# Token-routed gated FFN, then top-2 mixture-of-experts FFN, both with layernorm

A Trainium2 kernel in raw Bass, and a series of changes to it. Each change is traced through the code, then its result is given.

The kernel pushes 1024 tokens through two blocks in 38 steps: 8 weight chunks for each half of 512 tokens in the first block, then 11 for each half in the second. In every step the tensor engine forms the `up` products in the `z` banks, the scalar engine takes the silu, gpsimd (first block) or the vector engine (second block) multiplies by the per-token gate, and `down` accumulates into the half's two `y` banks two steps later. Weights, tokens and activations are split into high and low float32r parts, and three matmuls per product recover precision. Layernorm, token transposes, routing scores and gate transposes of a later half run mostly between the steps of an earlier one, and the transposes and scores borrow `y` banks. Each engine has its own program, and hand-counted semaphores order everything between them.

## The reference

~~~python
import numpy as np
import jax
import jax.numpy as jnp
def _softmax(x, axis=-1):
    return jax.nn.softmax(x, axis=axis)
def _gelu(x):
    return jax.nn.gelu(x, approximate=True)
def _silu(x):
    return jax.nn.silu(x)
def _sigmoid(x):
    return jax.nn.sigmoid(x)
def _layernorm(x, axis=-1, eps=1e-05):
    m = jnp.mean(x, axis=axis, keepdims=True)
    v = jnp.var(x, axis=axis, keepdims=True)
    return (x - m) / jnp.sqrt(v + eps)
def _scatter_add(tgt, idx, src, axis=0):
    return tgt.at[idx].add(src)
def _segment_sum(src, seg, n):
    return jax.ops.segment_sum(src, seg, n)
kernel_name = 'mk_xattn_ffn_d1_seqx_r8_4048bf'
def setup_inputs(seed: int=0):
    np.random.seed(seed)
    _w = jnp.asarray
    def _rec_inputs():
        import jax
        import jax.numpy as jnp
        _rk = jax.random.key(seed)
        x = -0.000125 + 0.9999 * jax.random.normal(jax.random.fold_in(_rk, 1), (4, 256, 256), jnp.float32)
        _lenS = 256 - jax.random.randint(jax.random.fold_in(_rk, 7), (4,), 0, max(1, 256 // 4) + 1, jnp.int32)
        _lenS2 = 256 - jax.random.randint(jax.random.fold_in(_rk, 8), (4,), 0, max(1, 256 // 4) + 1, jnp.int32)
        itok_BxS_13_99985 = jax.random.randint(jax.random.fold_in(_rk, 11), (4, 256), 13, 99986, jnp.int32)
        _ctx_2048P = jax.random.normal(jax.random.fold_in(_rk, 12), (4, 16, 256), jnp.float32)
        _ctx_2048c = jax.random.dirichlet(jax.random.fold_in(_rk, 512), 0.3 * jnp.ones((16,), jnp.float32), (4, 256))
        _ctx_2048t = jnp.einsum('bsk,bkd->bsd', _ctx_2048c, _ctx_2048P)
        _ctx_2048t = _ctx_2048t * jax.lax.rsqrt(jnp.mean(jnp.square(_ctx_2048t)) + 1e-12) * 0.953939
        ctx_2048 = 6.82029e-06 + 0.0200006 * (_ctx_2048t + 0.3 * jax.random.normal(jax.random.fold_in(_rk, 612), (4, 256, 256), jnp.float32))
        return (x, itok_BxS_13_99985, ctx_2048)
    x, itok_BxS_13_99985, ctx_2048 = _rec_inputs()
    def _L0_xattn_setup():
        import jax, jax.numpy as jnp
        import numpy as np
        B, S, D = (4, 512, 256)
        E = 4
        F = 1024 // E
        VOCAB = 12500
        key = jax.random.key(seed)
        k1, k2, k3, k4, k5 = jax.random.split(key, 5)
        hidden_states = jax.random.normal(k1, (B, S, D), dtype=jnp.float32)
        token_ids = jax.random.randint(k2, (B, S), 0, VOCAB, dtype=jnp.int64)
        Wg = jax.random.normal(k3, (E, F, D), dtype=jnp.float32) * 0.02
        Wu = jax.random.normal(k4, (E, F, D), dtype=jnp.float32) * 0.02
        Wd = jax.random.normal(k5, (E, D, F), dtype=jnp.float32) * 0.02
        return {'hidden_states': hidden_states, 'token_ids': token_ids, 'Wg': Wg, 'Wu': Wu, 'Wd': Wd}
    _L0_xattn_all = _L0_xattn_setup()
    _L0_xattn_in = {k: v for k, v in _L0_xattn_all.items() if k in ()}
    del _L0_xattn_all
    def _L0_ffn_setup():
        import jax, jax.numpy as jnp
        import numpy as np
        TOP_K = 2
        key = jax.random.key(seed)
        ks = jax.random.split(key, 5)
        B, T, D, E, H = (4, 256, 256, 8, 176)
        s = 1.0 / np.sqrt(D)
        sh = 1.0 / np.sqrt(H)
        return {'x': jax.random.normal(ks[0], (B, T, D), dtype=jnp.float32), 'Wg': jax.random.normal(ks[1], (E, D), dtype=jnp.float32) * s, 'W1': jax.random.normal(ks[2], (E, H, D), dtype=jnp.float32) * s, 'W2': jax.random.normal(ks[3], (E, H, D), dtype=jnp.float32) * s, 'W3': jax.random.normal(ks[4], (E, D, H), dtype=jnp.float32) * sh}
    _L0_ffn_all = _L0_ffn_setup()
    _L0_ffn_in = {k: v for k, v in _L0_ffn_all.items() if k in ('Wg', 'W1', 'W2', 'W3')}
    del _L0_ffn_all
    return {'x': x, 'itok_BxS_13_99985': itok_BxS_13_99985, 'ctx_2048': ctx_2048, 'L0_ffn_Wg': _L0_ffn_in['Wg'], 'L0_ffn_W1': _L0_ffn_in['W1'], 'L0_ffn_W2': _L0_ffn_in['W2'], 'L0_ffn_W3': _L0_ffn_in['W3']}
def reference(x, itok_BxS_13_99985, ctx_2048, L0_ffn_Wg, L0_ffn_W1, L0_ffn_W2, L0_ffn_W3):
    import jax
    import jax.numpy as jnp
    def _L0_xattn_ref(hidden_states, token_ids, Wg, Wu, Wd):
        import jax, jax.numpy as jnp
        import numpy as np
        B, S, D = (4, 512, 256)
        E = 4
        F = 1024 // E
        VOCAB = 12500
        tokens_per_expert = VOCAB // E
        tid = jnp.clip(token_ids, 0, VOCAB - 1)
        expert_ids = jnp.minimum(tid // tokens_per_expert, E - 1)
        out = jnp.zeros_like(hidden_states)
        for e in range(E):
            g = jax.nn.silu(jnp.einsum('bsd,fd->bsf', hidden_states, Wg[e]))
            u = jnp.einsum('bsd,fd->bsf', hidden_states, Wu[e])
            y = jnp.einsum('bsf,df->bsd', g * u, Wd[e])
            out = jnp.where((expert_ids == e)[..., None], y, out)
        return out
    def _L0_ffn_ref(x, Wg, W1, W2, W3):
        import jax, jax.numpy as jnp
        import numpy as np
        TOP_K = 2
        E = Wg.shape[0]
        scores = jnp.einsum('btd,ed->bte', x, Wg)
        topk_s, topk_i = jax.lax.top_k(scores, TOP_K)
        probs = jax.nn.softmax(topk_s, axis=-1)
        onehot = (topk_i[..., None] == jnp.arange(E)).astype(x.dtype)
        w = jnp.einsum('btk,btke->bte', probs, onehot)
        y = jnp.zeros_like(x)
        for e in range(E):
            h = jax.nn.silu(jnp.einsum('btd,hd->bth', x, W1[e])) * jnp.einsum('btd,hd->bth', x, W2[e])
            y = y + w[..., e:e + 1] * jnp.einsum('bth,dh->btd', h, W3[e])
        return y
    x = x + _L0_xattn_ref(_layernorm(x, axis=-1), itok_BxS_13_99985, ctx_2048, ctx_2048, ctx_2048)
    x = x + _L0_ffn_ref(_layernorm(x, axis=-1), L0_ffn_Wg, L0_ffn_W1, L0_ffn_W2, L0_ffn_W3)
    return x
_drawn_inputs = setup_inputs
def setup_inputs(seed=0):
    import zlib
    import numpy as np
    out = dict(_drawn_inputs(seed))
    spreads = {}
    factors = {}
    for name, (base, spread) in spreads.items():
        noise = np.random.default_rng([zlib.crc32(name.encode()), seed]).standard_normal(out[name].shape)
        drawn = base * np.exp(spread * noise) if base else spread * noise
        out[name] = jnp.asarray(drawn.astype(out[name].dtype))
    for name, factor in factors.items():
        out[name] = (out[name] * factor).astype(out[name].dtype)
    return out
~~~

## The kernel

This version passes the check below.

~~~python
from contextlib import ExitStack
import concourse.bass as bass
from concourse import mybir
from concourse.alu_op_type import AluOpType as ALU
F32 = mybir.dt.float32
F32R = mybir.dt.float32r
I32 = mybir.dt.int32
U32 = mybir.dt.uint32
ACT = mybir.ActivationFunctionType
P = 128
TOKENS, D = 1024, 256
TILES = TOKENS // P
HALF_TILES = TILES // 2
HALF = HALF_TILES * P
KD = D // P
VOCAB, EXPERTS1, FF1 = 12500, 4, 256
EXPERTS2, FF2 = 8, 176
CHUNKS = (EXPERTS1 * FF1 // P, EXPERTS2 * FF2 // P)
ROWS = (P // EXPERTS1, P // EXPERTS2)
UPS = (1, 2)
UP_COLS = tuple(n * KD * P for n in UPS)
PIECE = tuple(n + D for n in UP_COLS)
LAG = 2
EPS = 1e-5
RING = 8
WARM = (4, 4)
RSQRT_SEED = 0x5F3759DF - 0x400000 - 2**31
NEWTON_STEPS = 3
PER_EXPERT = VOCAB // EXPERTS1
STEPS = [(b, h, c) for b in range(2) for h in range(2) for c in range(CHUNKS[b])]
FIRST = {(b, h): STEPS.index((b, h, 0)) for b in range(2) for h in range(2)}
LAST = {(b, h): FIRST[b, h] + CHUNKS[b] - 1 for b in range(2) for h in range(2)}
NSTEPS = len(STEPS)
SPLIT_AT = {q: (0, q + 2) for q in range(CHUNKS[0] - 2)}
SPLIT_AT |= {FIRST[0, 1] + 2 * c: (1, c) for c in range(4)}
SPLIT_AT |= {FIRST[1, 0] + c - 4: (1, c) for c in range(4, CHUNKS[1])}
C_IDENT, C_IOTA = 0, P
CONSTS = P + EXPERTS2
def ffn_moe(nc, x, token_ids, weights1, weights2, router, consts, out):
    x_v = x.rearrange("(p t) d -> p t d", t=TILES)
    out_v = out.rearrange("(p t) d -> p t d", t=TILES)
    ctx = ExitStack()
    with ctx:
        def sb(name, shape, dt=F32):
            return ctx.enter_context(nc.sbuf_tensor(name, shape, dt))
        def sem(name):
            return ctx.enter_context(nc.semaphore(name))
        x_sb = sb("x_sb", [P, TILES, D])
        x2_sb = sb("x2_sb", [P, TILES, D])
        norm = sb("norm", [P, HALF_TILES, D])
        out_sb = x_sb
        ids_sb = sb("ids_sb", [P, TILES], I32)
        consts_sb = sb("consts_sb", [P, CONSTS])
        router_raw = sb("router_raw", [P, KD, EXPERTS2])
        router_hl = sb("router_hl", [P, KD, 2, EXPERTS2], F32R)
        raw = sb("raw", [P, RING, PIECE[1]])
        w_hi = (sb("w_hi1", [P, CHUNKS[0], PIECE[0]], F32R), sb("w_hi2", [P, CHUNKS[1], PIECE[1]], F32R))
        w_lo = (sb("w_lo1", [P, CHUNKS[0], PIECE[0]], F32R), sb("w_lo2", [P, CHUNKS[1], PIECE[1]], F32R))
        hT_hi = sb("hT_hi", [P, 2, KD, HALF], F32R)
        hT_lo = sb("hT_lo", [P, 2, KD, HALF], F32R)
        gate = sb("gate", [P, 2, HALF])
        gate_rows = sb("gate_rows", [P, TILES, P])
        silu = sb("silu", [P, 2, HALF])
        gated = sb("gated", [P, 2, HALF])
        act = sb("act", [P, 2, HALF])
        act_hi = sb("act_hi", [P, 2, HALF], F32R)
        act_lo = sb("act_lo", [P, 2, HALF], F32R)
        reached = sb("reached", [P, EXPERTS1 + 1, TILES])
        one_hot = sb("one_hot", [P, EXPERTS1, TILES])
        stats = sb("stats", [P, TILES, 6])
        mv = sb("mv", [P, HALF_TILES, 2])
        var = sb("var", [P, HALF_TILES])
        seed = sb("seed", [P, HALF_TILES], I32)
        rstd = sb("rstd", [P, HALF_TILES])
        newton = sb("newton", [P, HALF_TILES])
        score_part = sb("score_part", [P, HALF_TILES, EXPERTS2])
        score = sb("score", [P, HALF_TILES, EXPERTS2])
        top = sb("top", [P, HALF_TILES, 8])
        top_i = sb("top_i", [P, HALF_TILES, 8], U32)
        gap = sb("gap", [P, HALF_TILES])
        th = sb("th", [P, HALF_TILES])
        prob = sb("prob", [P, 2, HALF_TILES])
        pick = sb("pick", [P, 2, HALF_TILES, EXPERTS2])
        w_tok = sb("w_tok", [P, HALF_TILES, EXPERTS2])
        z = [ctx.enter_context(nc.psum_tensor(f"z{i}", [P, HALF], F32)) for i in range(4)]
        y = [[ctx.enter_context(nc.psum_tensor(f"y{h}{i}", [P, 2 * D], F32)) for i in range(2)] for h in range(2)]
        x_in = [sem(f"x_in{i}") for i in range(TILES // 2)]
        ids_in, consts_in, router_in = sem("ids_in"), sem("consts_in"), sem("router_in")
        w_in = [[sem(f"w_in{b}_{c}") for c in range(CHUNKS[b])] for b in range(2)]
        w_hi_done, w_lo_pool, w_lo_vector = sem("w_hi_done"), sem("w_lo_pool"), sem("w_lo_vector")
        router_split = sem("router_split")
        pool_chain, dve_chain = sem("pool_chain"), sem("dve_chain")
        gate_rows_done = sem("gate_rows_done")
        gate_T, gate_done = sem("gate_T"), sem("gate_done")
        norm_done, norm_T, hT_hi_done, hT_lo_done = sem("norm_done"), sem("norm_T"), sem("hT_hi_done"), sem("hT_lo_done")
        scored, gap_done, th_done = sem("scored"), sem("gap_done"), sem("th_done")
        up_done, silu_done, gated_done, act_done = sem("up_done"), sem("silu_done"), sem("gated_done"), sem("act_done")
        act_hi_done, act_lo_done, down_done = sem("act_hi_done"), sem("act_lo_done"), sem("down_done")
        y_read, out_ready, stored = sem("y_read"), sem("out_ready"), sem("stored")
        block = ctx.enter_context(nc.Block())
        ident = consts_sb[:, C_IDENT:C_IDENT + P]
        iota = consts_sb[:, C_IOTA:C_IOTA + EXPERTS2]
        def piece_no(b, c):
            return b * CHUNKS[0] + c + 1
        def lo_by_vector(b, c):
            return b == 0 and c % 2 == 1
        def wait_lo(engine, b, c):
            if lo_by_vector(b, c):
                engine.wait_ge(w_lo_vector, c // 2 + 1)
            elif b == 0:
                engine.wait_ge(w_lo_pool, c // 2 + 1)
            else:
                engine.wait_ge(w_lo_pool, CHUNKS[0] // 2 + c + 1)
        def raw_piece(b, c):
            return raw[:, (piece_no(b, c) - 1) % RING, 0:PIECE[b]]
        def ln_no(b, h):
            return 2 * b + h
        def gate_bank(b, h):
            return y[1][h] if b == 0 else y[h][0]
        def tiles_of(h):
            return range(h * HALF_TILES, (h + 1) * HALF_TILES)
        @block.sync
        def _(sp):
            def load_piece(b, c):
                if piece_no(b, c) > RING:
                    n = piece_no(b, c) - RING - 1
                    wait_lo(sp, *((0, n) if n < CHUNKS[0] else (1, n - CHUNKS[0])))
                sp.dma_start(raw_piece(b, c), (weights1, weights2)[b][:, c, :]).then_inc(w_in[b][c], 16)
            def load_x(i):
                sp.dma_start(x_sb[:, 2 * i:2 * i + 2, :], x_v[:, 2 * i:2 * i + 2, :]).then_inc(x_in[i], 16)
            load_x(0)
            load_x(1)
            sp.dma_start(consts_sb[:], consts).then_inc(consts_in, 16)
            sp.dma_start(ids_sb[:], token_ids).then_inc(ids_in, 16)
            for c in range(3):
                load_piece(0, c)
            load_x(2)
            load_x(3)
            for c in range(3, CHUNKS[0]):
                load_piece(0, c)
            sp.dma_start(router_raw[:], router).then_inc(router_in, 16)
            for c in range(CHUNKS[1]):
                load_piece(1, c)
            for n in range(4):
                sp.wait_ge(out_ready, n + 1)
                sp.dma_start(out_v[:, 2 * n:2 * n + 2, :], out_sb[:, 2 * n:2 * n + 2, :]).then_inc(stored, 16)
            sp.wait_ge(stored, 64)
        @block.gpsimd
        def _(pool):
            def weight_lo(b, c):
                pool.wait_ge(w_hi_done, piece_no(b, c))
                nc.gpsimd.tensor_tensor(w_lo[b][:, c, :], raw_piece(b, c), w_hi[b][:, c, :].bitcast(F32),
                                        ALU.subtract).then_inc(w_lo_pool, 1)
            nc.gpsimd.memset(reached[:, 0, :], 1.0).then_inc(pool_chain, 1)
            nc.gpsimd.memset(reached[:, EXPERTS1, :], 0.0).then_inc(pool_chain, 1)
            pool.wait_ge(ids_in, 16)
            for e in range(1, EXPERTS1):
                nc.gpsimd.tensor_scalar(reached[:, e, :], ids_sb[:], float(e * PER_EXPERT), None, ALU.is_ge)\
                    .then_inc(pool_chain, 1)
            pool.wait_ge(pool_chain, EXPERTS1 + 1)
            nc.gpsimd.tensor_tensor(one_hot[:], reached[:, 0:EXPERTS1, :], reached[:, 1:, :], ALU.subtract)\
                .then_inc(pool_chain, 1)
            weight_lo(0, 0)
            pool.wait_ge(pool_chain, EXPERTS1 + 2)
            for h in range(2):
                t0 = h * HALF_TILES
                rows = gate_rows[:, t0:t0 + HALF_TILES, :].rearrange("p t (e r) -> p t e r", r=ROWS[0])
                picks = one_hot[:, :, t0:t0 + HALF_TILES].rearrange("p e t -> p t e").unsqueeze(3)
                nc.gpsimd.tensor_copy(rows, picks.to_broadcast([P, HALF_TILES, EXPERTS1, ROWS[0]]))\
                    .then_inc(gate_rows_done, 1)
            for q, (b, h, c) in enumerate(STEPS):
                if b == 0:
                    pool.wait_ge(silu_done, q + 1)
                    if q >= 2:
                        pool.wait_ge(act_done, q - 1)
                    if c == 0:
                        pool.wait_ge(gate_done, ln_no(b, h) + 1)
                    nc.gpsimd.tensor_tensor(gated[:, q % 2, :], silu[:, q % 2, :], gate[:, h, :], ALU.mult)\
                        .then_inc(gated_done, 1)
                if q in SPLIT_AT and not lo_by_vector(*SPLIT_AT[q]):
                    weight_lo(*SPLIT_AT[q])
        @block.scalar
        def _(act_e):
            def weight_hi(b, c):
                act_e.wait_ge(w_in[b][c], 16)
                nc.scalar.copy(w_hi[b][:, c, :], raw_piece(b, c)).then_inc(w_hi_done, 1)
            def tokens_hi(b, h):
                for k in range(KD):
                    act_e.wait_ge(norm_T, KD * ln_no(b, h) + k + 1)
                    if b == 1 and k == 0:
                        act_e.wait_ge(up_done, LAST[0, h] + 1)
                    nc.scalar.copy(hT_hi[:, h, k, :], y[h][k][:]).then_inc(hT_hi_done, 1)
            def gates_out(b, h):
                act_e.wait_ge(gate_T, ln_no(b, h) + 1)
                if b == 1:
                    act_e.wait_ge(gated_done, LAST[0, h] + 1)
                nc.scalar.copy(gate[:, h, :], gate_bank(b, h)[:]).then_inc(gate_done, 1)
            def round_act(q):
                act_e.wait_ge(act_done, q + 1)
                if q >= 2:
                    act_e.wait_ge(down_done, q - 1)
                nc.scalar.copy(act_hi[:, q % 2, :], act[:, q % 2, :]).then_inc(act_hi_done, 1)
            nc.scalar.preload_act_table(ACT.Silu)
            weight_hi(0, 0)
            weight_hi(0, 1)
            tokens_hi(0, 0)
            gates_out(0, 0)
            gates_out(0, 1)
            for q, (b, h, c) in enumerate(STEPS):
                act_e.wait_ge(up_done, q + 1)
                if q >= 2:
                    act_e.wait_ge(act_done, q - 1)
                nc.scalar.activation(silu[:, q % 2, :], z[2 * (q % 2)][:], ACT.Silu).then_inc(silu_done, 1)
                if q >= 1:
                    round_act(q - 1)
                if (b, h, c) == (0, 0, 3):
                    act_e.wait_ge(router_in, 16)
                    nc.scalar.copy(router_hl[:, :, 0, :], router_raw[:]).then_inc(router_split, 1)
                if (b, h, c) == (0, 0, 4):
                    tokens_hi(0, 1)
                for hh in range(2):
                    q0 = LAST[0, hh] + 1
                    if q == q0 + 5:
                        tokens_hi(1, hh)
                    if q == q0 + 6:
                        act_e.wait_ge(gap_done, hh + 1)
                        nc.scalar.activation(th[:], gap[:], ACT.Tanh, scale=0.5).then_inc(th_done, 1)
                    if q == q0 + 8:
                        gates_out(1, hh)
                if q in SPLIT_AT:
                    weight_hi(*SPLIT_AT[q])
            round_act(NSTEPS - 1)
        @block.vector
        def _(dve):
            chain = [0]
            def link(ins):
                chain[0] += 1
                ins.then_inc(dve_chain, 1)
                dve.wait_ge(dve_chain, chain[0])
            def statistics(h, src):
                tiles = tiles_of(h)
                for t in tiles:
                    if src is x_sb and t % 2 == 0:
                        dve.wait_ge(x_in[t // 2], 16)
                    last = nc.vector.bn_stats(stats[:, t, :], src[:, t, :])
                link(last)
                for i, t in enumerate(tiles):
                    last = nc.vector.bn_aggr(mv[:, i, :], stats[:, t, :])
                link(last)
            def inverse_deviation():
                link(nc.vector.tensor_scalar(var[:], mv[:, :, 1], EPS, 0.5, ALU.add, ALU.mult))
                link(nc.vector.tensor_scalar(seed[:], var[:].bitcast(I32), 1, None, ALU.logical_shift_right))
                link(nc.vector.tensor_scalar(rstd[:].bitcast(I32), seed[:], -1.0, float(RSQRT_SEED), ALU.mult, ALU.add))
                for _ in range(NEWTON_STEPS):
                    link(nc.vector.tensor_tensor(newton[:], rstd[:], rstd[:], ALU.mult))
                    link(nc.vector.tensor_tensor(newton[:], newton[:], var[:], ALU.mult))
                    link(nc.vector.scalar_tensor_tensor(rstd[:], newton[:], 1.5, rstd[:], ALU.subtract, ALU.mult))
            def normalise(b, h, src):
                if ln_no(b, h):
                    dve.wait_ge(norm_T, KD * ln_no(b, h))
                for i, t in enumerate(tiles_of(h)):
                    nc.vector.tensor_scalar(norm[:, i, :], src[:, t, :], mv[:, i, 0:1], rstd[:, i:i + 1],
                                            ALU.subtract, ALU.mult).then_inc(norm_done, 1)
            def tokens_lo(b, h):
                for k in range(KD):
                    dve.wait_ge(hT_hi_done, KD * ln_no(b, h) + k + 1)
                    nc.vector.tensor_tensor(hT_lo[:, h, k, :], y[h][k][:], hT_hi[:, h, k, :].bitcast(F32),
                                            ALU.subtract).then_inc(hT_lo_done, 1)
            def add_block(b, h, src, dst, done):
                dve.wait_ge(down_done, LAST[b, h] + 1)
                for i in range(2):
                    t = h * HALF_TILES + 2 * i
                    ins = nc.vector.tensor_tensor(dst[:, t:t + 2, :].rearrange("p t d -> p (t d)"), y[h][i][:],
                                                  src[:, t:t + 2, :].rearrange("p t d -> p (t d)"), ALU.add)
                    ins.then_inc(done, 1)
            def best_two(h):
                dve.wait_ge(scored, h + 1)
                sc = y[h][0][:, 0:HALF_TILES * 2 * EXPERTS2].rearrange("p (t a e) -> p t a e", a=2, e=EXPERTS2)
                link(nc.vector.tensor_copy(score_part[:], sc[:, :, 1, :]))
                link(nc.vector.tensor_tensor(score[:], sc[:, :, 0, :], score_part[:], ALU.add))
                for i in range(HALF_TILES):
                    last = nc.vector.max(top[:, i, :], score[:, i, :])
                link(last)
                for i in range(HALF_TILES):
                    last = nc.vector.max_index(top_i[:, i, :], top[:, i, :], score[:, i, :])
                link(last)
                nc.vector.tensor_tensor(gap[:], top[:, :, 1], top[:, :, 0], ALU.subtract).then_inc(gap_done, 1)
                for j in range(2):
                    last = nc.vector.tensor_tensor(
                        pick[:, j, :, :], iota.unsqueeze(1).to_broadcast([P, HALF_TILES, EXPERTS2]),
                        top_i[:, :, j:j + 1].to_broadcast([P, HALF_TILES, EXPERTS2]), ALU.is_equal)
                link(last)
            def softmax_gates(h):
                dve.wait_ge(th_done, h + 1)
                for j, s in enumerate((-0.5, 0.5)):
                    last = nc.vector.tensor_scalar(prob[:, j, :], th[:], s, 0.5, ALU.mult, ALU.add)
                link(last)
                for j in range(2):
                    last = nc.vector.tensor_tensor(
                        pick[:, j, :, :], pick[:, j, :, :],
                        prob[:, j, :].unsqueeze(2).to_broadcast([P, HALF_TILES, EXPERTS2]), ALU.mult)
                link(last)
                link(nc.vector.tensor_tensor(w_tok[:], pick[:, 0, :, :], pick[:, 1, :, :], ALU.add))
                for i, t in enumerate(tiles_of(h)):
                    nc.vector.tensor_copy(gate_rows[:, t, :].rearrange("p (e r) -> p e r", r=ROWS[1]),
                                          w_tok[:, i, :].unsqueeze(2).to_broadcast([P, EXPERTS2, ROWS[1]]))\
                        .then_inc(gate_rows_done, 1)
            def act_low(q):
                dve.wait_ge(act_hi_done, q + 1)
                if q >= 2:
                    dve.wait_ge(down_done, q - 1)
                nc.vector.tensor_tensor(act_lo[:, q % 2, :], act[:, q % 2, :], act_hi[:, q % 2, :].bitcast(F32),
                                        ALU.subtract).then_inc(act_lo_done, 1)
            def weight_lo(b, c):
                dve.wait_ge(w_hi_done, piece_no(b, c))
                nc.vector.tensor_tensor(w_lo[b][:, c, :], raw_piece(b, c), w_hi[b][:, c, :].bitcast(F32),
                                        ALU.subtract).then_inc(w_lo_vector, 1)
            statistics(0, x_sb)
            inverse_deviation()
            normalise(0, 0, x_sb)
            tokens_lo(0, 0)
            weight_lo(0, 1)
            for q, (b, h, c) in enumerate(STEPS):
                if b == 1:
                    dve.wait_ge(up_done, q + 1)
                    if c == 0:
                        dve.wait_ge(gate_done, ln_no(b, h) + 1)
                    nc.vector.tensor_tensor(gated[:, q % 2, :], gate[:, h, :], z[2 * (q % 2) + 1][:], ALU.mult)\
                        .then_inc(gated_done, 1)
                if q >= 1:
                    act_low(q - 1)
                dve.wait_ge(gated_done, q + 1)
                if b == 0:
                    nc.vector.tensor_tensor(act[:, q % 2, :], gated[:, q % 2, :], z[2 * (q % 2)][:], ALU.mult)\
                        .then_inc(act_done, 1)
                else:
                    dve.wait_ge(silu_done, q + 1)
                    nc.vector.tensor_tensor(act[:, q % 2, :], gated[:, q % 2, :], silu[:, q % 2, :], ALU.mult)\
                        .then_inc(act_done, 1)
                if q in SPLIT_AT and lo_by_vector(*SPLIT_AT[q]):
                    weight_lo(*SPLIT_AT[q])
                if q == 3:
                    dve.wait_ge(router_split, 1)
                    nc.vector.tensor_tensor(router_hl[:, :, 1, :], router_raw[:], router_hl[:, :, 0, :].bitcast(F32),
                                            ALU.subtract).then_inc(router_split, 1)
                if q == 1:
                    statistics(1, x_sb)
                if q == 2:
                    inverse_deviation()
                if q == 3:
                    normalise(0, 1, x_sb)
                if q == 4:
                    tokens_lo(0, 1)
                for hh in range(2):
                    q0 = LAST[0, hh] + 1
                    if q == q0 + 2:
                        add_block(0, hh, x_sb, x2_sb, y_read)
                    if q == q0 + 3:
                        dve.wait_ge(y_read, 2 * hh + 2)
                        statistics(hh, x2_sb)
                    if q == q0 + 4:
                        inverse_deviation()
                        normalise(1, hh, x2_sb)
                    if q == q0 + 5:
                        tokens_lo(1, hh)
                    if q == q0 + 6:
                        best_two(hh)
                    if q == q0 + 7:
                        softmax_gates(hh)
                if q == LAST[1, 0] + 3:
                    add_block(1, 0, x2_sb, out_sb, out_ready)
            act_low(NSTEPS - 1)
            add_block(1, 1, x2_sb, out_sb, out_ready)
        @block.tensor
        def _(pe):
            def transpose_gates(b, h, bank):
                for i, t in enumerate(tiles_of(h)):
                    pe.wait_ge(gate_rows_done, h + 1 if b == 0 else 2 + t + 1)
                    last = nc.tensor.transpose(bank[:, i * P:(i + 1) * P], gate_rows[:, t, :], ident)
                last.then_inc(gate_T, 1)
            def transpose_tokens(b, h):
                for k in range(KD):
                    for i in range(HALF_TILES):
                        pe.wait_ge(norm_done, HALF_TILES * ln_no(b, h) + i + 1)
                        last = nc.tensor.transpose(y[h][k][:, i * P:(i + 1) * P], norm[:, i, k * P:(k + 1) * P], ident)
                    last.then_inc(norm_T, 1)
            def route_scores(h):
                pe.wait_ge(hT_lo_done, KD * ln_no(1, h) + KD)
                pe.wait_ge(router_split, 2)
                for i in range(HALF_TILES):
                    cols = slice(i * P, (i + 1) * P)
                    o = y[h][0][:, i * 2 * EXPERTS2:(i + 1) * 2 * EXPERTS2]
                    for j, k in enumerate((0, 1)):
                        if k == KD - 1:
                            for kk in range(KD):
                                nc.tensor.matmul(o[:, 0:EXPERTS2], hT_lo[:, h, kk, cols], router_hl[:, kk, 0, :],
                                                 start=False, stop=False)
                        last = nc.tensor.matmul(o, hT_hi[:, h, k, cols],
                                                router_hl[:, k, :, :].rearrange("p a e -> p (a e)"),
                                                start=(k == 0), stop=(k == KD - 1))
                last.then_inc(scored, 1)
            def up(q):
                b, h, c = STEPS[q]
                wait_lo(pe, b, c)
                if c == 0:
                    pe.wait_ge(hT_lo_done, KD * ln_no(b, h) + KD)
                if q >= 2:
                    pe.wait_ge(act_done, q - 1)
                for m in range(UPS[b]):
                    bank = z[2 * (q % 2) + m]
                    for k in range(KD):
                        cols = slice((m * KD + k) * P, (m * KD + k + 1) * P)
                        nc.tensor.matmul(bank[:], w_lo[b][:, c, cols], hT_hi[:, h, k, :], start=(k == 0), stop=False)
                        nc.tensor.matmul(bank[:], w_hi[b][:, c, cols], hT_lo[:, h, k, :], start=False, stop=False)
                        last = nc.tensor.matmul(bank[:], w_hi[b][:, c, cols], hT_hi[:, h, k, :], start=False,
                                                stop=(k == KD - 1))
                last.then_inc(up_done, 1)
            def down(q):
                b, h, c = STEPS[q]
                pe.wait_ge(act_lo_done, q + 1)
                wd = slice(UP_COLS[b], PIECE[b])
                for i in range(HALF_TILES):
                    rows = slice(i * P, (i + 1) * P)
                    o = y[h][i // 2][:, (i % 2) * D:(i % 2 + 1) * D]
                    first = c == 0 and i % 2 == 0
                    for j, (a, w) in enumerate(((act_lo, w_hi), (act_hi, w_lo), (act_hi, w_hi))):
                        last = nc.tensor.matmul(o, a[:, q % 2, rows], w[b][:, c, wd], start=(first and j == 0),
                                                stop=(c == CHUNKS[b] - 1 and j == 2), skip_group_check=True)
                last.then_inc(down_done, 1)
            def warm(n):
                pe.wait_ge(w_hi_done, 1)
                for _ in range(n):
                    nc.tensor.matmul(z[3][:], w_hi[0][:, 0, 0:P], w_hi[0][:, 0, 0:HALF], start=True, stop=True)
            pe.wait_ge(consts_in, 16)
            warm(WARM[0])
            transpose_tokens(0, 0)
            warm(WARM[1])
            transpose_gates(0, 0, gate_bank(0, 0))
            for q in range(NSTEPS + LAG):
                if q < NSTEPS:
                    up(q)
                if q == 0:
                    transpose_gates(0, 1, gate_bank(0, 1))
                if q == 4:
                    pe.wait_ge(gate_done, 2)
                    transpose_tokens(0, 1)
                for hh in range(2):
                    q0 = LAST[0, hh] + 1
                    if q == q0 + 5:
                        pe.wait_ge(y_read, 2 * hh + 2)
                        transpose_tokens(1, hh)
                    if q == q0 + 6:
                        route_scores(hh)
                    if q == q0 + 8:
                        transpose_gates(1, hh, gate_bank(1, hh))
                if q >= LAG:
                    b, h, c = STEPS[q - LAG]
                    if c == 0:
                        if b == 0:
                            pe.wait_ge(hT_lo_done, KD * ln_no(0, h) + KD)
                        else:
                            pe.wait_ge(gate_done, ln_no(1, h) + 1)
                    down(q - LAG)
def kernel(x, itok_BxS_13_99985, ctx_2048, L0_ffn_Wg, L0_ffn_W1, L0_ffn_W2, L0_ffn_W3):
    import numpy as np
    import concourse.bacc as bacc
    from concourse.bass_utils import run_bass_kernel_spmd
    c1, c2 = CHUNKS
    ctx = np.asarray(ctx_2048)
    up1 = ctx.reshape(EXPERTS1, c1, ROWS[0], KD, P).transpose(4, 1, 3, 0, 2).reshape(P, c1, KD * P)
    down1 = ctx.reshape(EXPERTS1, D, c1, ROWS[0]).transpose(0, 3, 2, 1).reshape(P, c1, D)
    ups2 = [np.asarray(w).reshape(EXPERTS2, c2, ROWS[1], KD, P).transpose(4, 1, 3, 0, 2).reshape(P, c2, KD * P)
            for w in (L0_ffn_W1, L0_ffn_W2)]
    down2 = np.asarray(L0_ffn_W3).reshape(EXPERTS2, D, c2, ROWS[1]).transpose(0, 3, 2, 1).reshape(P, c2, D)
    consts = np.zeros((P, CONSTS), np.float32)
    consts[:, C_IDENT:C_IDENT + P] = np.eye(P)
    consts[:, C_IOTA:] = np.arange(EXPERTS2)
    arrays = {
        "x_dram": np.ascontiguousarray(np.asarray(x).reshape(TOKENS, D)),
        "token_ids_dram": np.ascontiguousarray(np.asarray(itok_BxS_13_99985).reshape(P, TILES)),
        "weights1_dram": np.ascontiguousarray(np.concatenate([up1, down1], axis=2)),
        "weights2_dram": np.ascontiguousarray(np.concatenate([*ups2, down2], axis=2)),
        "router_dram": np.ascontiguousarray(np.asarray(L0_ffn_Wg).reshape(EXPERTS2, KD, P).transpose(2, 1, 0)),
        "consts_dram": consts,
    }
    nc = bacc.Bacc("TRN2", target_bir_lowering=False, num_devices=1)
    ins = [nc.dram_tensor(n, a.shape, mybir.dt.from_np(a.dtype), kind="ExternalInput").ap() for n, a in arrays.items()]
    out = nc.dram_tensor("out_dram", (TOKENS, D), F32, kind="ExternalOutput").ap()
    ffn_moe(nc, *ins, out)
    r = run_bass_kernel_spmd(nc, [arrays], core_ids=[0])
    return r.results[0]["out_dram"].reshape(np.asarray(x).shape)
~~~

## The check

Each version is built for the chip and then run in the instruction-level simulator with its race detector on. The run must end, and the outputs must be finite and agree with the reference within bounds. A version can fail by a data race (a PSUM bank conflict among them), a semaphore race, a deadlock, NaN or inf, wrong values, a read of memory that it has not written, or a refusal by the build. The simulator fills memory that was never written with NaN and refuses most reads of bytes that still belong to an earlier tile.

## Change 1, to the kernel above

~~~diff
--- before.py
+++ after.py
@@ -72,7 +72,7 @@
         var = sb("var", [P, HALF_TILES])
         seed = sb("seed", [P, HALF_TILES], I32)
         rstd = sb("rstd", [P, HALF_TILES])
-        newton = sb("newton", [P, HALF_TILES])
+        half_neg = sb("half_neg", [P, HALF_TILES])
         score_part = sb("score_part", [P, HALF_TILES, EXPERTS2])
         score = sb("score", [P, HALF_TILES, EXPERTS2])
         top = sb("top", [P, HALF_TILES, 8])
@@ -96,6 +96,7 @@
         scored, gap_done, th_done = sem("scored"), sem("gap_done"), sem("th_done")
         up_done, silu_done, gated_done, act_done = sem("up_done"), sem("silu_done"), sem("gated_done"), sem("act_done")
         act_hi_done, act_lo_done, down_done = sem("act_hi_done"), sem("act_lo_done"), sem("down_done")
+        var_done, rstd_done = sem("var_done"), sem("rstd_done")
         y_read, out_ready, stored = sem("y_read"), sem("out_ready"), sem("stored")
         block = ctx.enter_context(nc.Block())
         ident = consts_sb[:, C_IDENT:C_IDENT + P]
@@ -151,24 +152,35 @@
                 pool.wait_ge(w_hi_done, piece_no(b, c))
                 nc.gpsimd.tensor_tensor(w_lo[b][:, c, :], raw_piece(b, c), w_hi[b][:, c, :].bitcast(F32),
                                         ALU.subtract).then_inc(w_lo_pool, 1)
+            def inverse_deviation(b, h):
+                pool.wait_ge(var_done, ln_no(b, h) + 1)
+                nc.gpsimd.tensor_tensor(rstd[:], var[:], half_neg[:], ALU.pow).then_inc(rstd_done, 1)
+            nc.gpsimd.memset(half_neg[:], -0.5).then_inc(pool_chain, 1)
             nc.gpsimd.memset(reached[:, 0, :], 1.0).then_inc(pool_chain, 1)
             nc.gpsimd.memset(reached[:, EXPERTS1, :], 0.0).then_inc(pool_chain, 1)
             pool.wait_ge(ids_in, 16)
             for e in range(1, EXPERTS1):
                 nc.gpsimd.tensor_scalar(reached[:, e, :], ids_sb[:], float(e * PER_EXPERT), None, ALU.is_ge)\
                     .then_inc(pool_chain, 1)
-            pool.wait_ge(pool_chain, EXPERTS1 + 1)
+            pool.wait_ge(pool_chain, EXPERTS1 + 2)
             nc.gpsimd.tensor_tensor(one_hot[:], reached[:, 0:EXPERTS1, :], reached[:, 1:, :], ALU.subtract)\
                 .then_inc(pool_chain, 1)
             weight_lo(0, 0)
-            pool.wait_ge(pool_chain, EXPERTS1 + 2)
+            pool.wait_ge(pool_chain, EXPERTS1 + 3)
             for h in range(2):
                 t0 = h * HALF_TILES
                 rows = gate_rows[:, t0:t0 + HALF_TILES, :].rearrange("p t (e r) -> p t e r", r=ROWS[0])
                 picks = one_hot[:, :, t0:t0 + HALF_TILES].rearrange("p e t -> p t e").unsqueeze(3)
                 nc.gpsimd.tensor_copy(rows, picks.to_broadcast([P, HALF_TILES, EXPERTS1, ROWS[0]]))\
                     .then_inc(gate_rows_done, 1)
+            inverse_deviation(0, 0)
             for q, (b, h, c) in enumerate(STEPS):
+                if q == 2:
+                    inverse_deviation(0, 1)
+                for hh in range(2):
+                    q0 = LAST[0, hh] + 1
+                    if q == q0 + 4:
+                        inverse_deviation(1, hh)
                 if b == 0:
                     pool.wait_ge(silu_done, q + 1)
                     if q >= 2:
@@ -248,14 +260,9 @@
                     last = nc.vector.bn_aggr(mv[:, i, :], stats[:, t, :])
                 link(last)
             def inverse_deviation():
-                link(nc.vector.tensor_scalar(var[:], mv[:, :, 1], EPS, 0.5, ALU.add, ALU.mult))
-                link(nc.vector.tensor_scalar(seed[:], var[:].bitcast(I32), 1, None, ALU.logical_shift_right))
-                link(nc.vector.tensor_scalar(rstd[:].bitcast(I32), seed[:], -1.0, float(RSQRT_SEED), ALU.mult, ALU.add))
-                for _ in range(NEWTON_STEPS):
-                    link(nc.vector.tensor_tensor(newton[:], rstd[:], rstd[:], ALU.mult))
-                    link(nc.vector.tensor_tensor(newton[:], newton[:], var[:], ALU.mult))
-                    link(nc.vector.scalar_tensor_tensor(rstd[:], newton[:], 1.5, rstd[:], ALU.subtract, ALU.mult))
+                nc.vector.tensor_scalar(var[:], mv[:, :, 1], EPS, None, ALU.add).then_inc(var_done, 1)
             def normalise(b, h, src):
+                dve.wait_ge(rstd_done, ln_no(b, h) + 1)
                 if ln_no(b, h):
                     dve.wait_ge(norm_T, KD * ln_no(b, h))
                 for i, t in enumerate(tiles_of(h)):
~~~

The change replaces the vector engine's Newton chain with a gpsimd `pow` over `var` and `half_neg`, handed over through `var_done` and `rstd_done`, and issued ahead of the step's `gated` product. Two things are to be checked: whether each `var_done` count that gpsimd awaits is reachable without that step's `gated_done`, and whether the `pool_chain` waits cover the `half_neg`, `reached` and `one_hot` writes before their reads.

At step 2 gpsimd first runs `inverse_deviation(0, 1)`, which waits for `var_done` at `ln_no(b, h) + 1` = 2. Only behind it stands the `gated` product that raises `gated_done` to 3. On the vector engine `var_done` reaches 1 before the loop. Its second increment comes from `inverse_deviation()` under `if q == 2:`, and that line stands after `dve.wait_ge(gated_done, q + 1)`, a wait for 3, while steps 0 and 1 have given 2.

So gpsimd keeps back the third `gated_done` until `var_done` is 2, and the vector engine keeps back the second `var_done` until `gated_done` is 3. Neither moves. `act_done` stays at 2, so scalar's `round_act(2)`, which needs 3, stops too. Step 12 holds the same circle with `var_done` 3 and `gated_done` 13, but is never reached.

On `pool_chain`, the `half_neg` memset, two `reached` memsets and three comparisons give 6, which is `EXPERTS1 + 2`; the subtraction gives 7, `EXPERTS1 + 3`. Those waits cover their reads. The run still cannot end.

Verdict: it deadlocks.

Result: the version deadlocked.

~~~text
DeadlockException: Deadlock detected!
simulate(): machine quiescent with 8 timeline(s) still parked — deadlock:
  Core 0: DVE waits for PL, PL waits for DVE.
  Core 0: DVE is stuck at I-546 (TensorTensor, kernel.py:341): gated_done (Sem144) is 2 and must be >= 3. PL I-127 (TensorTensor, kernel.py:190) would add 1, but comes 2 instructions after I-124, where PL is stuck; 35 more instructions would add to it.
  Core 0: PL is stuck at I-124 (TensorTensor, kernel.py:157): var_done (Sem149) is 1 and must be >= 2. DVE I-547 (TensorScalarPtr, kernel.py:263) would add 1, but comes 1 instruction after I-546, where DVE is stuck; 2 more instructions would add to it.
[cut]
~~~

## Change 2, to the kernel above

~~~diff
--- before.py
+++ after.py
@@ -157,7 +157,7 @@
             for e in range(1, EXPERTS1):
                 nc.gpsimd.tensor_scalar(reached[:, e, :], ids_sb[:], float(e * PER_EXPERT), None, ALU.is_ge)\
                     .then_inc(pool_chain, 1)
-            pool.wait_ge(pool_chain, EXPERTS1 + 1)
+            pool.wait_ge(pool_chain, EXPERTS1 + 2)
             nc.gpsimd.tensor_tensor(one_hot[:], reached[:, 0:EXPERTS1, :], reached[:, 1:, :], ALU.subtract)\
                 .then_inc(pool_chain, 1)
             weight_lo(0, 0)
~~~

The change raises the gpsimd wait on `pool_chain` before the `one_hot` subtraction from `EXPERTS1 + 1` to `EXPERTS1 + 2`. Two things are to be checked: whether the `pool_chain` increments issued before that wait add up to the awaited count, and whether the later `EXPERTS1 + 2` wait covers the `one_hot` write before the `gate_rows` copies read it.

Before the changed wait gpsimd issues two memsets, on `reached[:, 0, :]` and `reached[:, EXPERTS1, :]`, and a loop `for e in range(1, EXPERTS1)` of three comparisons. Each adds 1 to `pool_chain`, so the count can reach 5. The wait now asks for `EXPERTS1 + 2` = 6. The only other increment in the kernel is the one on the `one_hot` subtraction, which stands directly behind this wait on the same queue. gpsimd waits for an increment that its own next instruction would make.

The later wait, also for 6, would cover the `one_hot` write, because that subtraction is the sixth increment. It is never reached.

The stop spreads. `gate_rows_done` stays 0, so `transpose_gates(0, 0, ...)` on the tensor engine parks. `gate_T` stays 0, so scalar parks in `gates_out(0, 0)`. The vector engine finishes `weight_lo(0, 1)` and parks at step 0 on `gated_done`. The sync engine parks on `w_lo_pool` before reloading the first ring slot. No engine can proceed, which is a deadlock.

Verdict: it deadlocks.

Result: the version deadlocked.

~~~text
DeadlockException: Deadlock detected!
simulate(): machine quiescent with 36 timeline(s) still parked — deadlock:
  core 0 I-1039: parked on DeviceAcquire { device: Engine { engine: PE, component: WAIT_STAGE }, role: OTHER, parts: DeviceParts { mask: 65535, mode: 0 } }
  core 0 I-1039: parked on SemWait { wait: SyncWait { sync_type: semaphore, id: 132, ant_name: Some("gate_rows_done"), wait_mode: sem_ge_imm, wait_value: Some(1), wait_reg: None }, receive_overhead_ns: 29 }
  core 0 I-1041: parked on DeviceAcquire { device: Engine { engine: PE, component: WAIT_STAGE }, role: OTHER, parts: DeviceParts { mask: 65535, mode: 0 } }
  core 0 I-1043: parked on DeviceAcquire { device: Engine { engine: PE, component: WAIT_STAGE }, role: OTHER, parts: DeviceParts { mask: 65535, mode: 0 } }
[cut]
~~~

## Change 3, to the kernel above

~~~diff
--- before.py
+++ after.py
@@ -72,7 +72,7 @@
         var = sb("var", [P, HALF_TILES])
         seed = sb("seed", [P, HALF_TILES], I32)
         rstd = sb("rstd", [P, HALF_TILES])
-        newton = sb("newton", [P, HALF_TILES])
+        half_neg = sb("half_neg", [P, HALF_TILES])
         score_part = sb("score_part", [P, HALF_TILES, EXPERTS2])
         score = sb("score", [P, HALF_TILES, EXPERTS2])
         top = sb("top", [P, HALF_TILES, 8])
@@ -96,6 +96,7 @@
         scored, gap_done, th_done = sem("scored"), sem("gap_done"), sem("th_done")
         up_done, silu_done, gated_done, act_done = sem("up_done"), sem("silu_done"), sem("gated_done"), sem("act_done")
         act_hi_done, act_lo_done, down_done = sem("act_hi_done"), sem("act_lo_done"), sem("down_done")
+        var_done, rstd_done = sem("var_done"), sem("rstd_done")
         y_read, out_ready, stored = sem("y_read"), sem("out_ready"), sem("stored")
         block = ctx.enter_context(nc.Block())
         ident = consts_sb[:, C_IDENT:C_IDENT + P]
@@ -151,23 +152,28 @@
                 pool.wait_ge(w_hi_done, piece_no(b, c))
                 nc.gpsimd.tensor_tensor(w_lo[b][:, c, :], raw_piece(b, c), w_hi[b][:, c, :].bitcast(F32),
                                         ALU.subtract).then_inc(w_lo_pool, 1)
+            def inverse_deviation(b, h):
+                pool.wait_ge(var_done, ln_no(b, h) + 1)
+                nc.gpsimd.tensor_tensor(rstd[:], var[:], half_neg[:], ALU.pow).then_inc(rstd_done, 1)
+            nc.gpsimd.memset(half_neg[:], -0.5).then_inc(pool_chain, 1)
             nc.gpsimd.memset(reached[:, 0, :], 1.0).then_inc(pool_chain, 1)
             nc.gpsimd.memset(reached[:, EXPERTS1, :], 0.0).then_inc(pool_chain, 1)
             pool.wait_ge(ids_in, 16)
             for e in range(1, EXPERTS1):
                 nc.gpsimd.tensor_scalar(reached[:, e, :], ids_sb[:], float(e * PER_EXPERT), None, ALU.is_ge)\
                     .then_inc(pool_chain, 1)
-            pool.wait_ge(pool_chain, EXPERTS1 + 1)
+            pool.wait_ge(pool_chain, EXPERTS1 + 2)
             nc.gpsimd.tensor_tensor(one_hot[:], reached[:, 0:EXPERTS1, :], reached[:, 1:, :], ALU.subtract)\
                 .then_inc(pool_chain, 1)
             weight_lo(0, 0)
-            pool.wait_ge(pool_chain, EXPERTS1 + 2)
+            pool.wait_ge(pool_chain, EXPERTS1 + 3)
             for h in range(2):
                 t0 = h * HALF_TILES
                 rows = gate_rows[:, t0:t0 + HALF_TILES, :].rearrange("p t (e r) -> p t e r", r=ROWS[0])
                 picks = one_hot[:, :, t0:t0 + HALF_TILES].rearrange("p e t -> p t e").unsqueeze(3)
                 nc.gpsimd.tensor_copy(rows, picks.to_broadcast([P, HALF_TILES, EXPERTS1, ROWS[0]]))\
                     .then_inc(gate_rows_done, 1)
+            inverse_deviation(0, 0)
             for q, (b, h, c) in enumerate(STEPS):
                 if b == 0:
                     pool.wait_ge(silu_done, q + 1)
@@ -177,6 +183,12 @@
                         pool.wait_ge(gate_done, ln_no(b, h) + 1)
                     nc.gpsimd.tensor_tensor(gated[:, q % 2, :], silu[:, q % 2, :], gate[:, h, :], ALU.mult)\
                         .then_inc(gated_done, 1)
+                if q == 2:
+                    inverse_deviation(0, 1)
+                for hh in range(2):
+                    q0 = LAST[0, hh] + 1
+                    if q == q0 + 4:
+                        inverse_deviation(1, hh)
                 if q in SPLIT_AT and not lo_by_vector(*SPLIT_AT[q]):
                     weight_lo(*SPLIT_AT[q])
         @block.scalar
@@ -248,14 +260,9 @@
                     last = nc.vector.bn_aggr(mv[:, i, :], stats[:, t, :])
                 link(last)
             def inverse_deviation():
-                link(nc.vector.tensor_scalar(var[:], mv[:, :, 1], EPS, 0.5, ALU.add, ALU.mult))
-                link(nc.vector.tensor_scalar(seed[:], var[:].bitcast(I32), 1, None, ALU.logical_shift_right))
-                link(nc.vector.tensor_scalar(rstd[:].bitcast(I32), seed[:], -1.0, float(RSQRT_SEED), ALU.mult, ALU.add))
-                for _ in range(NEWTON_STEPS):
-                    link(nc.vector.tensor_tensor(newton[:], rstd[:], rstd[:], ALU.mult))
-                    link(nc.vector.tensor_tensor(newton[:], newton[:], var[:], ALU.mult))
-                    link(nc.vector.scalar_tensor_tensor(rstd[:], newton[:], 1.5, rstd[:], ALU.subtract, ALU.mult))
+                nc.vector.tensor_scalar(var[:], mv[:, :, 1], EPS, None, ALU.add).then_inc(var_done, 1)
             def normalise(b, h, src):
+                dve.wait_ge(rstd_done, ln_no(b, h) + 1)
                 if ln_no(b, h):
                     dve.wait_ge(norm_T, KD * ln_no(b, h))
                 for i, t in enumerate(tiles_of(h)):
~~~

The change replaces the vector engine's Newton chain with a gpsimd `pow` over `var` and `half_neg`, handed over through `var_done` and `rstd_done`, and issued after the step's `gated` product. Two things are to be checked: whether the `var_done` and `rstd_done` waits form no cycle with `gated_done`, and whether the raised `pool_chain` waits cover the `half_neg`, `reached` and `one_hot` writes before their reads.

At step 2 gpsimd issues `gated`, taking `gated_done` to 3, and then waits for `var_done` 2. Of gpsimd's step 2 the vector engine needs only that 3 before it makes `act` and reaches `inverse_deviation()`, which gives `var_done` 2. The `pow` gives `rstd_done` 2 ahead of gpsimd's step 3, and `normalise(0, 1)` takes it at step 3. Step 12 runs the same way with `gated_done` 13, `var_done` 3 and `rstd_done` 3. At step 20 the vector engine makes `gated` itself, and chunk 4's low weights were issued at step 16. Apart from the two engines' own chains, the first pair needs only `x_in`, `ids_in` and `w_hi_done`. No circle forms.

`var` is rewritten only after the previous `normalise` awaited `rstd_done`. `rstd` is rewritten only after `tokens_lo` of the previous half, whose `hT_hi_done` follows `norm_T` and all its `norm_done`.

On `pool_chain`, `half_neg` gives 1, the `reached` memsets 2 and 3, and the comparisons 6, which is `EXPERTS1 + 2`. The subtraction gives 7, which is `EXPERTS1 + 3`. The second wait precedes both the `gate_rows` copies and every `pow`.

Verdict: it passes the check.

Result: the version passed the check.

## Change 4, on top of change 3

~~~diff
--- before.py
+++ after.py
@@ -26,6 +26,8 @@
 WARM = (4, 4)
 RSQRT_SEED = 0x5F3759DF - 0x400000 - 2**31
 NEWTON_STEPS = 3
+ADD, STATS, POW, NORM, TRANS, HI, LO, ROUTE, BEST, TANH, SOFT, GATE_T, GATE_OUT = (1, 2), (2, 3), (2, 3), (3, 4), ((4, 0), (5, 0)), (4, 5), (4, 5), ((5, 0), (6, 0)), (6, 6), (6, 6), (7, 7), ((8, 0), (8, 0)), (8, 8)
+L_STATS, L_POW, L_NORM, L_TRANS, L_HI, L_LO = 1, 2, 3, (4, 0), 4, 4
 PER_EXPERT = VOCAB // EXPERTS1
 STEPS = [(b, h, c) for b in range(2) for h in range(2) for c in range(CHUNKS[b])]
 FIRST = {(b, h): STEPS.index((b, h, 0)) for b in range(2) for h in range(2)}
@@ -166,14 +168,13 @@
             nc.gpsimd.tensor_tensor(one_hot[:], reached[:, 0:EXPERTS1, :], reached[:, 1:, :], ALU.subtract)\
                 .then_inc(pool_chain, 1)
             weight_lo(0, 0)
-            pool.wait_ge(pool_chain, EXPERTS1 + 3)
+            pool.wait_ge(pool_chain, EXPERTS1 + 2)
             for h in range(2):
                 t0 = h * HALF_TILES
                 rows = gate_rows[:, t0:t0 + HALF_TILES, :].rearrange("p t (e r) -> p t e r", r=ROWS[0])
                 picks = one_hot[:, :, t0:t0 + HALF_TILES].rearrange("p e t -> p t e").unsqueeze(3)
                 nc.gpsimd.tensor_copy(rows, picks.to_broadcast([P, HALF_TILES, EXPERTS1, ROWS[0]]))\
                     .then_inc(gate_rows_done, 1)
-            inverse_deviation(0, 0)
             for q, (b, h, c) in enumerate(STEPS):
                 if b == 0:
                     pool.wait_ge(silu_done, q + 1)
@@ -183,11 +184,10 @@
                         pool.wait_ge(gate_done, ln_no(b, h) + 1)
                     nc.gpsimd.tensor_tensor(gated[:, q % 2, :], silu[:, q % 2, :], gate[:, h, :], ALU.mult)\
                         .then_inc(gated_done, 1)
-                if q == 2:
+                if q == L_POW:
                     inverse_deviation(0, 1)
                 for hh in range(2):
-                    q0 = LAST[0, hh] + 1
-                    if q == q0 + 4:
+                    if q == LAST[0, hh] + 1 + POW[hh]:
                         inverse_deviation(1, hh)
                 if q in SPLIT_AT and not lo_by_vector(*SPLIT_AT[q]):
                     weight_lo(*SPLIT_AT[q])
@@ -228,16 +228,16 @@
                 if (b, h, c) == (0, 0, 3):
                     act_e.wait_ge(router_in, 16)
                     nc.scalar.copy(router_hl[:, :, 0, :], router_raw[:]).then_inc(router_split, 1)
-                if (b, h, c) == (0, 0, 4):
+                if q == L_HI:
                     tokens_hi(0, 1)
                 for hh in range(2):
                     q0 = LAST[0, hh] + 1
-                    if q == q0 + 5:
+                    if q == q0 + HI[hh]:
                         tokens_hi(1, hh)
-                    if q == q0 + 6:
+                    if q == q0 + TANH[hh]:
                         act_e.wait_ge(gap_done, hh + 1)
                         nc.scalar.activation(th[:], gap[:], ACT.Tanh, scale=0.5).then_inc(th_done, 1)
-                    if q == q0 + 8:
+                    if q == q0 + GATE_OUT[hh]:
                         gates_out(1, hh)
                 if q in SPLIT_AT:
                     weight_hi(*SPLIT_AT[q])
@@ -350,29 +350,28 @@
                     dve.wait_ge(router_split, 1)
                     nc.vector.tensor_tensor(router_hl[:, :, 1, :], router_raw[:], router_hl[:, :, 0, :].bitcast(F32),
                                             ALU.subtract).then_inc(router_split, 1)
-                if q == 1:
+                if q == L_STATS:
                     statistics(1, x_sb)
-                if q == 2:
                     inverse_deviation()
-                if q == 3:
+                if q == L_NORM:
                     normalise(0, 1, x_sb)
-                if q == 4:
+                if q == L_LO:
                     tokens_lo(0, 1)
                 for hh in range(2):
                     q0 = LAST[0, hh] + 1
-                    if q == q0 + 2:
+                    if q == q0 + ADD[hh]:
                         add_block(0, hh, x_sb, x2_sb, y_read)
-                    if q == q0 + 3:
+                    if q == q0 + STATS[hh]:
                         dve.wait_ge(y_read, 2 * hh + 2)
                         statistics(hh, x2_sb)
-                    if q == q0 + 4:
                         inverse_deviation()
+                    if q == q0 + NORM[hh]:
                         normalise(1, hh, x2_sb)
-                    if q == q0 + 5:
+                    if q == q0 + LO[hh]:
                         tokens_lo(1, hh)
-                    if q == q0 + 6:
+                    if q == q0 + BEST[hh]:
                         best_two(hh)
-                    if q == q0 + 7:
+                    if q == q0 + SOFT[hh]:
                         softmax_gates(hh)
                 if q == LAST[1, 0] + 3:
                     add_block(1, 0, x2_sb, out_sb, out_ready)
@@ -438,6 +437,19 @@
                 pe.wait_ge(w_hi_done, 1)
                 for _ in range(n):
                     nc.tensor.matmul(z[3][:], w_hi[0][:, 0, 0:P], w_hi[0][:, 0, 0:HALF], start=True, stop=True)
+            def between(q, late):
+                if (q, late) == L_TRANS:
+                    pe.wait_ge(gate_done, 2)
+                    transpose_tokens(0, 1)
+                for hh in range(2):
+                    q0 = LAST[0, hh] + 1
+                    if (q - q0, late) == TRANS[hh]:
+                        pe.wait_ge(y_read, 2 * hh + 2)
+                        transpose_tokens(1, hh)
+                    if (q - q0, late) == ROUTE[hh]:
+                        route_scores(hh)
+                    if (q - q0, late) == GATE_T[hh]:
+                        transpose_gates(1, hh, gate_bank(1, hh))
             pe.wait_ge(consts_in, 16)
             warm(WARM[0])
             transpose_tokens(0, 0)
@@ -448,18 +460,7 @@
                     up(q)
                 if q == 0:
                     transpose_gates(0, 1, gate_bank(0, 1))
-                if q == 4:
-                    pe.wait_ge(gate_done, 2)
-                    transpose_tokens(0, 1)
-                for hh in range(2):
-                    q0 = LAST[0, hh] + 1
-                    if q == q0 + 5:
-                        pe.wait_ge(y_read, 2 * hh + 2)
-                        transpose_tokens(1, hh)
-                    if q == q0 + 6:
-                        route_scores(hh)
-                    if q == q0 + 8:
-                        transpose_gates(1, hh, gate_bank(1, hh))
+                between(q, 0)
                 if q >= LAG:
                     b, h, c = STEPS[q - LAG]
                     if c == 0:
@@ -468,6 +469,7 @@
                         else:
                             pe.wait_ge(gate_done, ln_no(1, h) + 1)
                     down(q - LAG)
+                between(q, 1)
 def kernel(x, itok_BxS_13_99985, ctx_2048, L0_ffn_Wg, L0_ffn_W1, L0_ffn_W2, L0_ffn_W3):
     import numpy as np
     import concourse.bacc as bacc
~~~

The change moves layernorm and routing work to steps named by constants, adds `between` on the tensor engine, lowers the second `pool_chain` wait, and removes the gpsimd call `inverse_deviation(0, 0)`. Two things are to be checked: whether the `pool_chain` wait before the `gate_rows` copies covers the `one_hot` write, and whether `normalise(0, 0)` receives its `rstd_done` count before any work that depends on it.

`pool_chain` receives 1 from the `half_neg` memset, 2 from the `reached` memsets and 3 from the comparisons, so it stands at 6 before the `one_hot` subtraction, which makes the seventh increment. The wait before the `gate_rows` copies is now `EXPERTS1 + 2` = 6. It is already satisfied when the subtraction starts, and `weight_lo(0, 0)` in between awaits only `w_hi_done`. The copy reads `one_hot` with nothing awaited that marks its write. The Trainium skill, under "GPSIMD Engine Reference", describes this hazard for partitions that another core wrote. Here each core reads its own partitions, so what is broken is the check's ordering rule.

`normalise(0, 0)` waits for `rstd_done` 1, and with `inverse_deviation(0, 0)` gone the first `pow` stands in loop step `L_POW` = 2. gpsimd parks at step 0 on `silu_done`, which needs `up(0)`, `tokens_lo(0, 0)` and hence that `normalise`. This second fault is a deadlock.

The race is met first: besides gpsimd's own `pool_chain`, the copies need only `ids_in` and `w_hi_done`, neither of which depends on `rstd_done`.

Verdict: it fails with a data race.

Result: the version failed with a data race.

~~~text
RaceCondition: Single-core race (core 0)
READ(one_hot) without proper synchronization with prior op WRITE(one_hot) which is Pool instruction #12, but this READ is only synchronized with Pool instructions through #11.
Prior Instruction I-108 :  PL TensorTensor wait:S[pool_chain]>=6 out=[dt.float32@one_hot_set:[[32, 128], [1, 32]]] in=[dt.float32@reached_set:[[40, 128], [1, 32]], dt.float32@reached_set+8:[[40, 128], [1, 32]]] op=AluOpType.subtract  update:S[pool_chain]++1
Current Instruction I-112 :  PL TensorCopy wait:S[pool_chain]>=6 out=[dt.float32@gate_rows_set:[[1024, 128], [1, 512]]] in=[dt.float32@one_hot_set:[[32, 128], [1, 4], [8, 4], [0, 32]]]  update:S[gate_rows_done]++1
~~~

## Change 5, on top of change 3

~~~diff
--- before.py
+++ after.py
@@ -26,6 +26,8 @@
 WARM = (4, 4)
 RSQRT_SEED = 0x5F3759DF - 0x400000 - 2**31
 NEWTON_STEPS = 3
+ADD, STATS, POW, NORM, TRANS, HI, LO, ROUTE, BEST, TANH, SOFT, GATE_T, GATE_OUT = (1, 2), (2, 3), (2, 3), (3, 4), ((4, 0), (5, 0)), (4, 5), (4, 5), ((5, 0), (6, 0)), (6, 6), (6, 6), (7, 7), ((8, 0), (8, 0)), (8, 8)
+L_STATS, L_POW, L_NORM, L_TRANS, L_HI, L_LO = 1, 2, 3, (4, 0), 4, 4
 PER_EXPERT = VOCAB // EXPERTS1
 STEPS = [(b, h, c) for b in range(2) for h in range(2) for c in range(CHUNKS[b])]
 FIRST = {(b, h): STEPS.index((b, h, 0)) for b in range(2) for h in range(2)}
@@ -183,11 +185,10 @@
                         pool.wait_ge(gate_done, ln_no(b, h) + 1)
                     nc.gpsimd.tensor_tensor(gated[:, q % 2, :], silu[:, q % 2, :], gate[:, h, :], ALU.mult)\
                         .then_inc(gated_done, 1)
-                if q == 2:
+                if q == L_POW:
                     inverse_deviation(0, 1)
                 for hh in range(2):
-                    q0 = LAST[0, hh] + 1
-                    if q == q0 + 4:
+                    if q == LAST[0, hh] + 1 + POW[hh]:
                         inverse_deviation(1, hh)
                 if q in SPLIT_AT and not lo_by_vector(*SPLIT_AT[q]):
                     weight_lo(*SPLIT_AT[q])
@@ -228,16 +229,16 @@
                 if (b, h, c) == (0, 0, 3):
                     act_e.wait_ge(router_in, 16)
                     nc.scalar.copy(router_hl[:, :, 0, :], router_raw[:]).then_inc(router_split, 1)
-                if (b, h, c) == (0, 0, 4):
+                if q == L_HI:
                     tokens_hi(0, 1)
                 for hh in range(2):
                     q0 = LAST[0, hh] + 1
-                    if q == q0 + 5:
+                    if q == q0 + HI[hh]:
                         tokens_hi(1, hh)
-                    if q == q0 + 6:
+                    if q == q0 + TANH[hh]:
                         act_e.wait_ge(gap_done, hh + 1)
                         nc.scalar.activation(th[:], gap[:], ACT.Tanh, scale=0.5).then_inc(th_done, 1)
-                    if q == q0 + 8:
+                    if q == q0 + GATE_OUT[hh]:
                         gates_out(1, hh)
                 if q in SPLIT_AT:
                     weight_hi(*SPLIT_AT[q])
@@ -350,29 +351,28 @@
                     dve.wait_ge(router_split, 1)
                     nc.vector.tensor_tensor(router_hl[:, :, 1, :], router_raw[:], router_hl[:, :, 0, :].bitcast(F32),
                                             ALU.subtract).then_inc(router_split, 1)
-                if q == 1:
+                if q == L_STATS:
                     statistics(1, x_sb)
-                if q == 2:
                     inverse_deviation()
-                if q == 3:
+                if q == L_NORM:
                     normalise(0, 1, x_sb)
-                if q == 4:
+                if q == L_LO:
                     tokens_lo(0, 1)
                 for hh in range(2):
                     q0 = LAST[0, hh] + 1
-                    if q == q0 + 2:
+                    if q == q0 + ADD[hh]:
                         add_block(0, hh, x_sb, x2_sb, y_read)
-                    if q == q0 + 3:
+                    if q == q0 + STATS[hh]:
                         dve.wait_ge(y_read, 2 * hh + 2)
                         statistics(hh, x2_sb)
-                    if q == q0 + 4:
                         inverse_deviation()
+                    if q == q0 + NORM[hh]:
                         normalise(1, hh, x2_sb)
-                    if q == q0 + 5:
+                    if q == q0 + LO[hh]:
                         tokens_lo(1, hh)
-                    if q == q0 + 6:
+                    if q == q0 + BEST[hh]:
                         best_two(hh)
-                    if q == q0 + 7:
+                    if q == q0 + SOFT[hh]:
                         softmax_gates(hh)
                 if q == LAST[1, 0] + 3:
                     add_block(1, 0, x2_sb, out_sb, out_ready)
@@ -438,6 +438,19 @@
                 pe.wait_ge(w_hi_done, 1)
                 for _ in range(n):
                     nc.tensor.matmul(z[3][:], w_hi[0][:, 0, 0:P], w_hi[0][:, 0, 0:HALF], start=True, stop=True)
+            def between(q, late):
+                if (q, late) == L_TRANS:
+                    pe.wait_ge(gate_done, 2)
+                    transpose_tokens(0, 1)
+                for hh in range(2):
+                    q0 = LAST[0, hh] + 1
+                    if (q - q0, late) == TRANS[hh]:
+                        pe.wait_ge(y_read, 2 * hh + 2)
+                        transpose_tokens(1, hh)
+                    if (q - q0, late) == ROUTE[hh]:
+                        route_scores(hh)
+                    if (q - q0, late) == GATE_T[hh]:
+                        transpose_gates(1, hh, gate_bank(1, hh))
             pe.wait_ge(consts_in, 16)
             warm(WARM[0])
             transpose_tokens(0, 0)
~~~

The change moves gpsimd, scalar and vector layernorm work to steps named by constants, and defines `between` without calling it, so the tensor engine keeps its schedule. Two things are to be checked: whether scalar `tokens_hi(1, 0)` at `q0 + 4` can get `norm_T` from the tensor engine's `q0 + 5` without a cycle, and whether `var` and `rstd` are rewritten only after their last reads.

With `q0` = 8, scalar reaches `tokens_hi(1, 0)` at step 12, after `silu` of step 12 and `round_act(11)`, and waits for `norm_T` 5 and 6. The tensor engine makes them in iteration 13, after `up(13)` and a wait for `norm_done` up to 12. `up(13)` needs `act_done` 12, and `down(10)` before it needs `act_lo_done` 11. The vector engine gives both in step 11, along with `normalise(1, 0)`. The scalar work those rest on, `silu` of step 11 and `round_act(10)`, is already behind it. `rstd_done` 3 comes from gpsimd's step 10, after `gated_done` 11. The chain is open.

`var` is written before the loop and at steps 1, 10 and 19. Before each rewrite the vector engine has passed a `normalise` that awaited the preceding `rstd_done`, so the `pow` has read it.

`rstd` is rewritten at gpsimd steps 2, 10 and 19, behind `var_done` 2, 3 and 4. Before each of those increments stands a `tokens_lo` awaiting `hT_hi_done` 2, 4 or 6. That count follows `norm_T` and so 4, 8 or 12 `norm_done`, meaning the reads are over.

Verdict: it passes the check.

Result: the version passed the check.

## Change 6, on top of change 3

~~~diff
--- before.py
+++ after.py
@@ -162,7 +162,7 @@
             for e in range(1, EXPERTS1):
                 nc.gpsimd.tensor_scalar(reached[:, e, :], ids_sb[:], float(e * PER_EXPERT), None, ALU.is_ge)\
                     .then_inc(pool_chain, 1)
-            pool.wait_ge(pool_chain, EXPERTS1 + 2)
+            pool.wait_ge(pool_chain, EXPERTS1 + 1)
             nc.gpsimd.tensor_tensor(one_hot[:], reached[:, 0:EXPERTS1, :], reached[:, 1:, :], ALU.subtract)\
                 .then_inc(pool_chain, 1)
             weight_lo(0, 0)
~~~

The change lowers the gpsimd wait on `pool_chain` before the `one_hot` subtraction from `EXPERTS1 + 2` to `EXPERTS1 + 1`. Two things are to be checked: whether the `EXPERTS1 + 3` wait covers the `one_hot` write before the `gate_rows` copies and the `half_neg` write before `pow`, and whether the lowered count covers every write to `reached` that the subtraction reads.

In the version it starts from, `pool_chain` has seven increments: the `half_neg` memset, two `reached` memsets, three comparisons for `e` = 1, 2 and 3, and the `one_hot` subtraction. The wait for `EXPERTS1 + 3` = 7 needs all of them, so it covers `one_hot` before the `gate_rows` copies and `half_neg` before the `pow` that comes later on the queue. That place holds.

The subtraction reads `reached[:, 0:EXPERTS1, :]` and `reached[:, 1:, :]`, which together are rows 0 to 4. Rows 0 and 4 are written by increments 2 and 3, row 1 by the fourth, row 2 by the fifth and row 3 by the sixth. The wait is now for `EXPERTS1 + 1` = 5, a count reached with the `e` = 3 comparison still outstanding. Row 3 is read with no order behind its write.

Issue order on gpsimd does not stand in for the wait under the check. The Trainium skill, under "GPSIMD Engine Reference", describes the hazard for partitions another core wrote. Here each core reads its own partitions, so the check's race rule is what is broken.

Verdict: it fails with a data race.

Result: the version failed with a data race.

~~~text
RaceCondition: Single-core race (core 0)
READ(reached) without proper synchronization with prior op WRITE(reached) which is Pool instruction #11, but this READ is only synchronized with Pool instructions through #10.
Prior Instruction I-106 :  PL TensorScalarPtr out=[dt.float32@reached_set+24:[[40, 128], [1, 8]]] in=[dt.int32@ids_sb_set:[[8, 128], [1, 8]], 9375] op0=AluOpType.is_ge reverse0=False op1=AluOpType.bypass reverse1=False apply_transpose=False is_tensor_scalar_addr=False is_scalar_tensor_tensor=False is_tensor_tensor_scan=False negate_second_output=False  update:S[pool_chain]++1
[cut]
~~~
